# A change to a kernel

A Trainium2 kernel in raw Bass for eight cores. Each change is traced through the code before it is run; then its result is given, and at the end why.

## The inputs

From the reference program:

~~~python
kernel_name = 'mk_seq_postln_d1_jaxref_1024_2b0b7f'
~~~

The reference program's inputs, by name, type and shape, before any split over the cores:

~~~text
L0_attn_x: float32 [4, 4096, 1024]
L0_attn_W_in: float32 [1024, 3072]
L0_attn_b_in: float32 [3072]
L0_attn_k0: float32 [1, 1024, 128]
L0_attn_k1: float32 [1, 1024, 128]
L0_attn_gamma: float32 [1024]
L0_attn_beta: float32 [1024]
L0_attn_W_out: float32 [1024, 1024]
L0_attn_b_out: float32 [1024]
L0_ffn_norm1_w: float32 [1024]
L0_ffn_w1: float32 [4096, 1024]
L0_ffn_act_scale: float32 [1]
L0_ffn_act_bias: float32 [1]
L0_ffn_norm2_w: float32 [4096]
L0_ffn_w2: float32 [1024, 4096]
~~~

## The kernel

This version passes the check below. Parts that the changes do not touch are left out, as marked.

~~~python
import numpy as np
import ml_dtypes
import concourse.bass as bass
import concourse.mybir as mybir
from concourse.bass_utils import run_bass_kernel_spmd
F32 = mybir.dt.float32
BF16 = mybir.dt.bfloat16
F16 = mybir.dt.float16
F8 = mybir.dt.float8e4
OP = mybir.AluOpType
ACT = mybir.ActivationFunctionType
AX = mybir.AxisListType.X
BFnp = ml_dtypes.bfloat16
D = 1024
OPROJ = 3072
HID = 4096
KS = 128
TILE = 128
NHALO = 2
NT = 16
NALL = NHALO + NT
NWELEM = float(HID * D)
_TRIG_NAMES = ("wf1a", "wf1b", "wf2a", "wf2b", "winv1", "nwinv1", "winv2",
               "mc", "mi", "mb")
def _phase_pair(phase_int, sgn):
    P = np.mod(phase_int, 256).astype(np.int64)
    S = np.asarray(sgn, np.float64).copy()
    quarter = (P % 64 == 0)
    v0 = np.select([P == 0, P == 64, P == 128, P == 192], [0.0, 1.0, 0.0, -1.0])
    S = np.where(quarter, S * v0, S)
    P = np.where(quarter, 64, P)
    return P.astype(np.float32), S.astype(np.float32)
def _host_consts():
    N = 256
# ... lines 35 to 37 left out
    def put(name, phase, sgn):
        P, S = _phase_pair(phase, np.broadcast_to(np.asarray(sgn, np.float64),
                                                  P0.shape))
        c["P_" + name] = P
        c["SGN_" + name] = S
# ... lines 43 to 75 left out
_CONST_SPECS = (("trig_p", [128, 1280], BF16), ("trig_s", [128, 1280], BF16),
                ("ones_sq", [128, 128], F32))
_ENGS = ("tensor", "vector", "scalar", "gpsimd", "sync")
_DMA_LANES = {"DS": 12, "DQ": 12}
_SEMS = (("T", "V", "S", "Q")
         + tuple(f"DS{i}" for i in range(_DMA_LANES["DS"]))
         + tuple(f"DQ{i}" for i in range(_DMA_LANES["DQ"])))
_INC = {"tensor": "T", "vector": "V", "scalar": "S", "gpsimd": "Q"}
class Sch:
    def __init__(self):
        self.ops = {e: [] for e in _ENGS}
        self.cnt = {s: 0 for s in _SEMS}
        self.lane = {"DS": 0, "DQ": 0}
    @staticmethod
    def _flat(toks):
        out = []
        def rec(d):
            if not d:
                return
            if isinstance(d, tuple) and len(d) == 2 and isinstance(d[0], str):
                out.append(d)
                return
            for x in d:
                rec(x)
        rec(tuple(toks))
        return tuple(out)
    def op(self, eng, fn, after=(), inc=True):
        sem = _INC[eng] if inc else None
        if sem:
            self.cnt[sem] += 1
        self.ops[eng].append((fn, self._flat(after), sem, 1))
        return (sem, self.cnt[sem]) if sem else None
    def dma(self, eng, out, in_, after=(), **kw):
        q = "DQ" if eng == "gpsimd" else "DS"
        sem = f"{q}{self.lane[q]}"
        self.lane[q] = (self.lane[q] + 1) % _DMA_LANES[q]
        after = self._flat(after)
        if self.cnt[sem] > 0:
            after = after + ((sem, self.cnt[sem]),)
        self.cnt[sem] += 16
        self.ops[eng].append((lambda e: e.dma_start(out=out, in_=in_, **kw), after, sem, 16))
        return (sem, self.cnt[sem])
    def everything(self):
        return tuple((s, v) for s, v in self.cnt.items() if v > 0)
    def replay(self, eng_name, e, sems):
        waited = {}
        for fn, after, sem, by in self.ops[eng_name]:
            need = {}
            for s, v in after:
                if waited.get(s, 0) < v:
                    waited[s] = v
                    need[s] = v
            need = list(need.items())
            for s, v in need[:-1]:
                e.wait_ge(sems[s], v)
            inst = fn(e)
            if need:
                inst.wait_op(sems[need[-1][0]], need[-1][1], "sem-ge")
            if sem:
                inst.then_inc(sems[sem], by)
class Arena:
    def __init__(self, nc):
        self.nc = nc
        self.base = (nc.sbuf_base + 31) // 32 * 32
        self.total = nc.sbuf_top - self.base
        self.cur = 0
    def alloc(self, name, shape, dtype):
        per_part = int(np.prod(shape[1:])) * mybir.dt.size(dtype)
        off = (self.cur + 31) // 32 * 32
        self.cur = off + per_part
        assert self.cur <= self.total, \
            f"SBUF arena overflow at {name}: {self.cur} > {self.total}"
        return self.nc.alloc_sbuf_tensor_at(name, shape, dtype,
                                            offset=self.base + off)
def build_nc():
    nc = bass.Bass("TRN2", target_bir_lowering=False)
    dram = {}
    def din(name, shape, dtype=F32):
        dram[name] = nc.dram_tensor(name, shape, dtype, kind="ExternalInput").ap()
        return dram[name]
# ... lines 156 to 159 left out
    b_in = din("b_in", [1, OPROJ])
# ... lines 161 to 173 left out
    out_d = nc.dram_tensor("out", [NT * TILE, D], F32, kind="ExternalOutput").ap()
    sc_xp = nc.dram_tensor("sc_xp", [NT * TILE, D], BF16, kind="Internal").ap()
    ar = Arena(nc)
    A = ar.alloc
    ones_sq = A("ones_sq", [128, 128], F32)
    trig = A("trig", [128, 7 * 128], BF16)
    hm_s = A("hm_s", [128, NHALO], F32)
    cc = A("cc", [128, 4], F32)
    asab = A("asab", [128, 2], F32)
    wsum = [A(f"wsum{i}", [128, 32], F32) for i in range(2)]
    wq = [A(f"wq{i}", [128, 4], F32) for i in range(2)]
    ln = {p: A("ln" + p, [128, 5 * NALL], F32) for p in "12"}
    xp_t = [A("xp0", [128, D], BF16)]
    stat = A("stat", [128, 8 * NT], F32)
    ch = A("ch", [128, 8 * 2 * NT], F32)
    mv3 = A("mv3", [128, 5 * NT], F32)
    bnst = A("bnst", [128, 24], F32)
    ss2 = A("ss2", [128, 4 * NT], F32)
    am2 = A("am2", [128, 4 * NT], F32)
    stg = [A(f"stg{i}", [128, 1024], F32) for i in range(3)]
    stg7 = A("stg7", [128, 1024], F32)
    o_wq1 = ar.cur
    wq1 = A("wq1", [128, 8 * HID], F8)
    o_wq2 = ar.cur
    wq2a = A("wq2a", [128, 16 * D], F8)
    o_free = ar.cur
    Wg = [A(f"Wg{g}", [128, 8 * D], BF16) for g in range(3)]
    Wo = A("Wo", [128, 8 * D], BF16)
    o_K = ar.cur
    Ktab = [[A(f"K{k}{n}", [128, D], BF16) for n in "CIB"] for k in range(2)]
    o_beff = ar.cur
    beff = [A(f"beff{g}", [128, D], BF16) for g in range(3)]
    bo = A("bo", [128, D], BF16)
    o_xr = ar.cur
    xr = [A(f"xr{i}", [128, D], F32) for i in range(4)]
    o_xn = ar.cur
    xn = [A(f"xn{i}", [128, D], BF16) for i in range(2)]
    xnT = [A(f"xnT{i}", [128, D], BF16) for i in range(3)]
    o_v = ar.cur
    v_b = [A(f"v{i}", [128, D], BF16) for i in range(2)]
    x1_b = A("x1b", [128, D], BF16)
    o_x2 = ar.cur
    x2_b = A("x2b", [128, D], BF16)
    o_y1 = ar.cur
    y1 = [A(f"y1_{i}", [128, D], BF16) for i in range(2)]
    y2 = A("y2", [128, D], BF16)
    y2T = A("y2T", [128, D], BF16)
    Pb = [A(f"Pb{i}", [128, D], BF16) for i in range(4)]
    xpo = A("xpo", [128, D], BF16)
    ar.cur = o_wq1
    wst = [A(f"wst{i}", [128, D], F32) for i in range(8)]
    ar.cur = o_wq2
    stg += [A(f"stg{i}", [128, 1024], F32) for i in range(3, 7)] + [stg7]
    ar.cur = o_free + 8 * D * 2
    tg = [A(f"tg{i}", [128, 1280], BF16) for i in range(2)]
    tg += [A(f"tg{i}", [128, 1280], F32) for i in range(2, 5)]
    ar.cur = o_x2
    trigk = A("trigk", [128, 3 * 128], F32)
    gamma_s = A("gamma_s", [128, 8], F32)
    beta_s = A("beta_s", [128, 8], F32)
    assert ar.cur <= o_x2 + D * 2
    ar.cur = o_free
    wq2b = A("wq2b", [128, 16 * D], F8)
    ar.cur = o_free + 8 * D
    t1 = [A("t1_0", [128, D], F32)]
    sqj = [A("sqj0", [128, D], BF16)]
    q16 = [A("q16_0", [128, D], F16)]
    assert ar.cur == o_free + 8 * D * 2
    t1.append(A("t1_1", [128, D], F32))
    sqj.append(A("sqj1", [128, D], BF16))
    q16 += [A(f"q16_{i}", [128, D], F16) for i in (1, 2)]
    xp_t += [A(f"xp{i}", [128, D], BF16) for i in (1, 2)]
    xq2o = [A("xq2o0", [128, D], BF16)]
    assert ar.cur == o_free + 16 * D * 2
    nw2r = A("nw2r", [128, HID], BF16)
    xq2o.append(A("xq2o1", [128, D], BF16))
    xq1T1 = A("xq1T1", [128, D], BF16)
    assert ar.cur <= o_free + 24 * D * 2
    ar.cur = o_K
    t2f = {2: A("t2f2", [128, D], F32)}
    ar.cur = o_K + 3 * D * 2
    t2f[3] = A("t2f3", [128, D], F32)
    ar.cur = o_beff
    t2f[0], t2f[1] = (A(f"t2f{i}", [128, D], F32) for i in range(2))
    ar.cur = o_xr + 2 * D * 4
    r1s = [A(f"r1s{i}", [128, D], F32) for i in range(2)]
    ar.cur = o_xn
    xq1 = A("xq1", [128, D], BF16)
    xq1T = [A("xq1T0", [128, D], BF16), xq1T1]
    nw1r = A("nw1r", [128, D], BF16)
    ar.cur = o_v
    xq2T = [A(f"xq2T{i}", [128, D], BF16) for i in range(4)]
    assert ar.cur == o_y1
    out_t = A("outb", [128, D], F32)
    sch = Sch()
    op, dma = sch.op, sch.dma
    from contextlib import ExitStack
    ctx = ExitStack()
    ps = [ctx.enter_context(nc.psum_tensor(f"ps{i}", [128, 1024], F32)) for i in range(4)]
    sems = {s: ctx.enter_context(nc.semaphore("sem_" + s)) for s in _SEMS}
    free = {}
    F = free.get
    turn = [0, 1, 2, 3]
    def rot():
        i = turn.pop(0)
        turn.append(i)
        return i, F(f"ps{i}")
    def half(i, h):
        return ps[i][:, h * 512:(h + 1) * 512]
    def act(out, in_, func, after=(), **kw):
        return op("scalar", lambda e: e.activation(out, in_, func, **kw), after)
    def tt(out, a, b, o, after=()):
        return op("vector", lambda e: e.tensor_tensor(out, a, b, o), after)
    def ts(out, a, s1, s2, o0, o1=None, after=()):
        if o1 is None:
            return op("vector", lambda e: e.tensor_scalar(out, a, s1, None, o0), after)
        return op("vector", lambda e: e.tensor_scalar(out, a, s1, s2, o0, o1), after)
    def stt(out, a, s, b, o0, o1, after=()):
        return op("vector", lambda e: e.scalar_tensor_tensor(out, a, s, b, o0, o1), after)
    def table(sid, after=()):
        op("scalar", lambda e: e.add_instruction(mybir.InstLoadActFuncSet(
            name=nc.get_next_instruction_name(), act_func_set_id=sid, ins=[], outs=[])),
           after, inc=False)
    from concourse.hw_specs import get_activation_tables
    sin_set = log_set = None
    for _i, _funcs in enumerate(get_activation_tables(nc.m.arch).values()):
        fs = set(_funcs)
        if sin_set is None and ACT.Sin in fs:
            sin_set = _i
        if log_set is None and {ACT.Identity, ACT.Square, ACT.Relu, ACT.Abs, ACT.Sign,
                                ACT.Ln, ACT.Exp}.issubset(fs):
            log_set = _i
    MAGIC = 12582912.0
    tok_c = None
    for i, val in enumerate((1e-5, 1e-8, -MAGIC)):
        tok_c = op("vector", (lambda i, val: lambda e: e.memset(cc[:, i:i + 1], val))(i, val))
    eps5, eps8, nmagic = (cc[:, i:i + 1] for i in range(3))
    def xsrc(j):
        return x_halo[j * TILE:(j + 1) * TILE, :] if j < NHALO else \
            x_own[(j - NHALO) * TILE:(j - NHALO + 1) * TILE, :]
    tok_x, tok_ln1, tok_xn, tok_xnT, tok_xadd = {}, {}, {}, {}, {}
    tok_v, tok_x1, tok_x2, tok_y1, tok_y2, tok_y2T = {}, {}, {}, {}, {}, {}
    tok_r, tok_ln2, tok_st, out_ps = {}, {}, {}, {}
    def xload(j):
        tok_x[j] = dma("sync", xr[j % 4][:], xsrc(j), (F(f"xr{j % 4}"),))
    tok_tp = dma("sync", tg[0][:], dram["c_trig_p"])
    tok_ts = dma("sync", tg[1][:], dram["c_trig_s"])
    tok_bt = dma("sync", beta_s[:], beta_t)
    tok_gm = dma("sync", gamma_s[:], gamma_t)
    tok_kT = [dma("sync", stg[3 + k_][:], kT_d[k_]) for k_ in range(2)]
    xload(0)
    xload(1)
    tok_ones = dma("sync", ones_sq[:], dram["c_ones_sq"])
    acc = stg[5:8]
    tok_bin = []
    for g in range(3):
        z = op("vector", (lambda g: lambda e: e.memset(acc[g][:], 0.0))(g))
        tok_bin.append(dma("sync", acc[g][0:1, :], b_in[:, g * D:(g + 1) * D], (z,)))
    tok_hm = dma("sync", hm_s[:], hm)
    tok_wst = [None] * 24
    def wst_load(p, after=()):
        g, c = divmod(p, 8)
        tok_wst[p] = dma("gpsimd", wst[p % 8][:],
                         W_in[c * 128:(c + 1) * 128, g * D:(g + 1) * D], after)
    for p in range(8):
# ... lines 339 to 345 left out
    def trig_sin():
        tP, tA, tB, tC = (tg[i][:] for i in (0, 2, 3, 4))
        k = ts(tA, tP, _chi, None, OP.mult, after=(tok_tp,))
        k = stt(tB, tP, _clo, tA, OP.mult, OP.add, (k,))
        k = ts(tA, tP, 128.5, None, OP.is_gt, after=(k,))
        k = stt(tC, tA, -_thi, tB, OP.mult, OP.add, (k,))
        k = stt(tB, tA, -_tlo, tC, OP.mult, OP.add, (k,))
        tok_trig["s"] = act(tC, tB, ACT.Sin, (k,))
        table(log_set)
    def trig_signs():
        k = tok_trig["s"]
        tok_trig["k"] = tt(trigk[:], tg[4][:, 896:1280], tg[1][:, 896:1280], OP.mult, (k, tok_ts))
        tok_trig["f"] = tt(trig[:], tg[4][:, 0:896], tg[1][:, 0:896], OP.mult)
        free["tg"] = tok_trig["f"]
    wf = {n: trig[:, i * 128:(i + 1) * 128] for i, n in enumerate(_TRIG_NAMES[:7])}
    km = [trigk[:, i * 128:(i + 1) * 128] for i in range(3)]
    def rsqrt(tmp, dst, src, n, eps, after):
        a = act(tmp, src, ACT.Ln, (after, tok_c), scale=1.0 / n, bias=eps)
        return act(dst, tmp, ACT.Exp, (a,), scale=-0.5)
    def ln_stats(pre, j, buf, sink, after):
        nmu, sq, lv, rs, nmr = (ln[pre][:, 5 * j + i:5 * j + i + 1] for i in range(5))
        a = act(sink[:], buf[:], ACT.Identity, after, scale=-1.0 / D, accum_out=nmu)
        b = act(sink[:], buf[:], ACT.Square, (a,), bias=nmu, accum_out=sq)
        b = rsqrt(lv, rs, sq, D, eps5, b)
        return act(nmr, nmu, ACT.Identity, (b,), scale=rs)
    def ln_norm(pre, j, buf, dst, tok):
        rs, nmr = ln[pre][:, 5 * j + 3:5 * j + 4], ln[pre][:, 5 * j + 4:5 * j + 5]
        return act(dst[:], buf[:], ACT.Identity, (tok,), scale=rs, bias=nmr)
    def ln1(j):
        t = ln_stats("1", j, xr[j % 4], xn[j % 2], (tok_x[j], F(f"xn{j % 2}")))
        tok_xn[j] = ln_norm("1", j, xr[j % 4], xn[j % 2], t)
        if j < NHALO:
            free[f"xr{j % 4}"] = tok_xn[j]
        tok_xnT[j] = dma("sync", xnT[j % 3][:].rearrange("p (j r) -> p j r", j=8), xn[j % 2][:],
                         (tok_xn[j], F(f"xnT{j % 3}")), transpose=True)
        free[f"xn{j % 2}"] = tok_xnT[j]
    tok_wg = [None] * 3
    tok_beff = [None] * 3
    tok_cast, tok_acc = [None] * 24, [None] * 24
    def refill(p):
        if p + 8 < 24 and tok_cast[p] and tok_acc[p]:
            wst_load(p + 8, (tok_cast[p], tok_acc[p]))
    def cast(p):
        g, c = divmod(p, 8)
        tok_cast[p] = tok_wg[g] = act(
            Wg[g][:, c * D:(c + 1) * D], wst[p % 8][:], ACT.Identity,
            (tok_wst[p], tok_gm, F("tg") if g else None), scale=gamma_s[:, c:c + 1])
        refill(p)
    def beta_sum(p):
        g, c = divmod(p, 8)
        w = wst[p % 8]
        tok_acc[p] = stt(acc[g][:], w[:], beta_s[:, c:c + 1], acc[g][:], OP.mult, OP.add,
                         (tok_wst[p], tok_acc[p - 1] if c else (tok_bt, tok_bin[g])))
        refill(p)
    def bias(g):
        i, fr = rot()
        mm = None
        for h in range(2):
            mm = op("tensor", (lambda h: lambda e: e.matmul(
                half(i, h), ones_sq[:], acc[g][:, h * 512:(h + 1) * 512], start=True,
                stop=True))(h), (fr, tok_acc[8 * g + 7], tok_ones), inc=(h == 1))
        tok_beff[g] = act(beff[g][:], ps[i][:], ACT.Identity, (mm,))
        free[f"ps{i}"] = tok_beff[g]
        free[f"stg{5 + g}"] = mm
        if g == 2:
            free["wst"] = (tok_cast[23], tok_acc[23])
            free["x2"] = (tok_K[0], tok_K[1], tok_cast[23], tok_acc[23])
    tok_K = [None, None]
    def filter_part(k_, n):
        i, fr = rot()
        mm = None
        for h in range(2):
            mm = op("tensor", (lambda h: lambda e: e.matmul(
                half(i, h), km[n], stg[3 + k_][:, h * 512:(h + 1) * 512],
                start=True, stop=True))(h), (fr, tok_trig["k"], tok_kT[k_]), inc=(h == 1))
        tok_K[k_] = op("vector", lambda e: e.tensor_copy(Ktab[k_][n][:], ps[i][:]), (mm,))
        free[f"ps{i}"] = tok_K[k_]
        free[f"stg{3 + k_}"] = mm
    def project(j, g):
        i, fr = rot()
        mm = None
        for h in range(2):
            for c in range(8):
                mm = op("tensor", (lambda h, c: lambda e: e.matmul(
                    half(i, h), xnT[j % 3][:, c * 128:(c + 1) * 128],
                    Wg[g][:, c * D + h * 512:c * D + (h + 1) * 512],
                    start=(c == 0), stop=(c == 7)))(h, c),
                    (tok_xnT[j], tok_wg[g], fr) if h == 0 and c == 0 else (),
                    inc=(h == 1 and c == 7))
        if g == (2 if j >= 2 else j):
            free[f"xnT{j % 3}"] = mm
        return i, mm
    v_ps = {}
    def proj_v(j, out=True):
        v_ps[j] = project(j, 0)
        if j == NALL - 1:
            free["Wg0"] = free["sqj0"] = free["t1_0"] = free["q16_0"] = v_ps[j][1]
        if out:
            proj_v_out(j)
    def proj_v_out(j):
        i, mm = v_ps[j]
        dst = v_b[j % 2]
        t = tt(dst[:], ps[i][:], beff[0][:], OP.add, (mm, tok_beff[0], F(f"v{j % 2}")))
        free[f"ps{i}"] = t
        if j < NHALO:
            t = ts(dst[:], dst[:], hm_s[:, j:j + 1], None, OP.mult, after=(t, tok_hm))
        tok_v[j] = t
    def proj_gate(j, g):
        i, mm = project(j, g)
        dst = (x1_b, x2_b)[g - 1]
        t = tt(dst[:], ps[i][:], beff[g][:], OP.add, (mm, tok_beff[g], F(f"x{g}")))
        free[f"ps{i}"] = t
        (tok_x1, tok_x2)[g - 1][j] = t
        if j == NALL - 1:
            seam(g, mm, t)
    def conv_fwd(k_, prev, cur, tp, tc):
        banks = []
        for a, b in (("wf1a", "wf1b"), ("wf2a", "wf2b")):
            i, fr = rot()
            mm = None
            for h in range(2):
                s = slice(h * 512, (h + 1) * 512)
                op("tensor", (lambda a, i, h, s: lambda e: e.matmul(
                    half(i, h), wf[a], prev[:, s], start=True, stop=False))(a, i, h, s),
                    (fr, tp, tok_trig["f"]), inc=False)
                mm = op("tensor", (lambda b, i, h, s: lambda e: e.matmul(
                    half(i, h), wf[b], cur[:, s], start=False, stop=True))(b, i, h, s),
                    (tc,), inc=(h == 1))
            banks.append((i, mm))
        return banks
    def conv_prod(k_, banks):
        toks = []
        for n, (re, tab) in enumerate(((0, 0), (0, 1), (1, 1), (1, 2))):
            i, mm = banks[re]
            toks.append(tt(Pb[n][:], ps[i][:], Ktab[k_][tab][:], OP.mult,
                           (mm, tok_K[k_], F(f"Pb{n}"))))
            free[f"ps{i}"] = toks[-1]
        free[f"K{k_}"] = toks[-1]
        return toks
    def conv_inv(toks):
        i, fr = rot()
        mm = None
        for n, w in enumerate(("winv1", "winv2", "nwinv1", "winv2")):
            for h in range(2):
                s = slice(h * 512, (h + 1) * 512)
                mm = op("tensor", (lambda n, w, h, s: lambda e: e.matmul(
                    half(i, h), wf[w], Pb[n][:, s], start=(n == 0), stop=(n == 3),
                    skip_group_check=True))(n, w, h, s),
                    (fr, toks[n]), inc=(n == 3 and h == 1))
        for n in range(4):
            free[f"Pb{n}"] = mm
        return i, mm
    def gate1(j, i, mm):
        tok_y1[j] = tt(y1[j % 2][:], ps[i][:], x1_b[:], OP.mult,
                       (mm, tok_x1[j], F(f"y1_{j % 2}")))
        free[f"ps{i}"] = tok_y1[j]
        free["x1"] = tok_y1[j]
    def gate2(j, i, mm):
        tok_y2[j] = tt(y2[:], ps[i][:], x2_b[:], OP.mult, (mm, tok_x2[j], F("y2")))
        free[f"ps{i}"] = tok_y2[j]
        free["x2"] = tok_y2[j]
        tok_y2T[j] = dma("sync", y2T[:].rearrange("p (j r) -> p j r", j=8), y2[:],
                         (tok_y2[j], F("y2T")), transpose=True)
        free["y2"] = tok_y2T[j]
    def project_out(j):
        i, fr = rot()
        mm = None
        for h in range(2):
            for c in range(8):
                mm = op("tensor", (lambda h, c: lambda e: e.matmul(
                    half(i, h), y2T[:, c * 128:(c + 1) * 128],
                    Wo[:, c * D + h * 512:c * D + (h + 1) * 512],
                    start=(c == 0), stop=(c == 7)))(h, c),
                    (tok_y2T[j], tok_wo, fr) if h == 0 and c == 0 else (),
                    inc=(h == 1 and c == 7))
        free["y2T"] = mm
        out_ps[j] = (i, mm)
    def residual(j):
        i, mm = out_ps[j]
        b = xr[j % 4]
        tok_r[j] = stt(b[:], b[:], 2.0, ps[i][:], OP.mult, OP.add, (mm, tok_xadd[j]))
        free[f"ps{i}"] = tok_r[j]
    def w_piece(w, n):
        if w == 0:
            c, dc = divmod(n, 8)
            return (w1_t[dc * 128:(dc + 1) * 128, c * 1024:(c + 1) * 1024],
                    wq1[:, dc * HID + c * 1024:dc * HID + (c + 1) * 1024])
        return (w2_t[n * 128:(n + 1) * 128, :],
                (wq2a, wq2b)[n // 16][:, (n % 16) * D:(n % 16 + 1) * D])
    jobs = [("sum", 0, n) for n in range(32)] + [("sum", 1, n) for n in range(8)]
    for n in range(24):
        jobs += [("round", 0, n), ("sum", 1, 8 + n)]
    jobs += [("round", 0, n) for n in range(24, 32)]
    jobs += [("round", 1, n) for n in range(32)]
    jbuf = [k % 8 for k in range(96)]
    for n in range(32):
        may = [0, 1, 2, 7] + [b for b in (4, 5, 6) if n < 4 * (b - 3)]
        jbuf.append(min(may, key=lambda b: max([-1] + [k for k, x in enumerate(jbuf) if x == b])))
    jnext = [None] * 128
    first = []
    seen = {}
    for k_, b_ in enumerate(jbuf):
        if b_ in seen:
            jnext[seen[b_]] = k_
        else:
            first.append(k_)
        seen[b_] = k_
    jload = [None] * 128
    tok_wsum = [[None] * 32, [None] * 32]
    tok_wqd = {}
    tok_scale = [None, None]
    njob = [0]
    def job_load(k_):
        kind, w, n = jobs[k_]
        b = jbuf[k_]
        jload[k_] = dma("gpsimd", stg[b][:], w_piece(w, n)[0], (F(f"stg{b}"),))
    tok_u = {}
    def whole(k_):
        kind, w, n = jobs[k_]
        if kind == "round" and k_ not in tok_u:
            assert tok_scale[w]
            b = stg[jbuf[k_]]
            tok_u[k_] = op("gpsimd", lambda e: e.tensor_scalar(
                b[:], b[:], wq[w][:, 1:2], MAGIC, OP.mult, OP.add), (jload[k_], tok_scale[w]))
    def work(count):
        for k_ in range(njob[0], min(128, njob[0] + count)):
            kind, w, n = jobs[k_]
            b = stg[jbuf[k_]]
            whole(k_)
            if k_ + 1 < 128:
                whole(k_ + 1)
            if kind == "sum":
                t = act(b[:], b[:], ACT.Abs, (jload[k_],), accum_out=wsum[w][:, n:n + 1])
                tok_wsum[w][n] = t
            else:
                dst = w_piece(w, n)[1]
                over = free["wst"] if w == 0 else F(f"stg{3 + n // 4}") if n < 16 else \
                    free["Wg0"] if n < 24 else free["q1_0"]
                t = act(dst, b[:], ACT.Sign, (tok_u[k_], tok_c, over), bias=nmagic,
                        saturate=False)
                tok_wqd[w, n] = t
            free[f"stg{jbuf[k_]}"] = t
            if jnext[k_] is not None:
                job_load(jnext[k_])
        njob[0] = min(128, njob[0] + count)
    def mean_a(w):
        free[f"tot{w}"] = op("vector", lambda e: e.reduce_sum(
            wq[w][:, 0:1], wsum[w][:], axis=AX), tuple(tok_wsum[w]))
    def mean_b(w):
        i, fr = rot()
        mm = op("tensor", lambda e: e.matmul(ps[i][:, 0:1], ones_sq[:], wq[w][:, 0:1],
                                             start=True, stop=True), (fr, free[f"tot{w}"]))
        t = ts(wq[w][:, 2:3], ps[i][:, 0:1], 1.0 / NWELEM, 1e-5, OP.mult, OP.max, (mm,))
        free[f"ps{i}"] = t
        tok_scale[w] = op("vector", lambda e: e.reciprocal(wq[w][:, 1:2], wq[w][:, 2:3]), (t,))
    def wdone(w):
        return tuple(tok_wqd[w, n] for n in range(32))
    def col(buf, n, t, i):
        return buf[:, n * t + i:n * t + i + 1]
    def round_to(dst, src, m_col, toks, h=None):
        if h is None:
            h = 1 + n16[0] % 2
            n16[0] += 1
        a = ts(q16[h][:], src, m_col, 1536.0, OP.mult, OP.add, (toks, F(f"q16_{h}")))
        free[f"q16_{h}"] = b = ts(dst[0][:], q16[h][:], -1536.0, None, OP.add,
                                  after=(a, F(dst[1])))
        return a, b
    def scales(t, pre, amax, w, rs_tok, amax_tok):
        lv, rs, c, ic, m, kk = (col(ch, 8, 2 * t + pre, i) for i in range(6))
        cts = ts(c, amax, rs, 1e-5, OP.mult, OP.max, (rs_tok, amax_tok))
        a = op("vector", lambda e: e.reciprocal(ic, c), (cts,))
        tm = ts(m, ic, rs, 127.0, OP.mult, OP.mult, (a,))
        tk = ts(kk, c, wq[w][:, 2:3], 1.0 / 127.0, OP.mult, OP.mult)
        return {"m": m, "tm": tm, "k": kk, "tk": tk}
# ... lines 620 to 622 left out
    def xp_load(t):
        U[t] = {"ld": dma("sync", xp_t[t % 3][:], sc_xp[t * TILE:(t + 1) * TILE, :],
                          (F(f"xp{t % 3}"), tok_st[t + NHALO]))}
    def quant1_act(t):
        d = U[t]
        k = min(t, 1)
        ss = col(stat, 8, t, 0)
        d["sq"] = free[f"sqj{k}"] = act(sqj[k][:], xp_t[t % 3][:], ACT.Square,
                                        (d["ld"], F(f"sqj{k}")), accum_out=ss)
        d["rs"] = rsqrt(col(ch, 8, 2 * t, 0), col(ch, 8, 2 * t, 1), ss, D, eps8, d["sq"])
    def quant1_dve(t):
        d = U[t]
        k = min(t, 1)
        am = col(stat, 8, t, 1)
        b = tt(t1[k][:], xp_t[t % 3][:], nw1r[:], OP.mult, (d["ld"], tok_nw1[0], F(f"t1_{k}")))
        c = op("vector", lambda e: e.reduce_max(am, t1[k][:], axis=AX,
                                                apply_absolute_value=True), (b,))
        d.update(scales(t, 0, am, 0, d["rs"], c))
        free[f"t1_{k}"], q = round_to((xq1, "xq1"), t1[k][:], d["m"], (d["tm"], b),
                                      0 if t == 0 else None)
        if t == 0:
            free["q1_0"] = (d["sq"], q)
        d["xT"] = dma("sync", xq1T[t % 2][:].rearrange("p (j r) -> p j r", j=8), xq1[:],
                      (q, F(f"xq1T{t % 2}")), transpose=True)
        free["xq1"] = d["xT"]
    def quant1(t):
        quant1_act(t)
        quant1_dve(t)
    def up_mm(t, c, i):
        d = U[t]
        mm = None
        for h in range(2):
            for dc in range(8):
                o = dc * HID + c * 1024 + h * 512
                mm = op("tensor", (lambda dc, h, o: lambda e: e.matmul(
                    half(i, h), xq1T[t % 2][:, dc * 128:(dc + 1) * 128], wq1[:, o:o + 512],
                    start=(dc == 0), stop=(dc == 7)))(dc, h, o),
                    (d["xT"], F(f"ps{i}"), wdone(0) if t == 0 and c == 0 else None)
                    if h == 0 and dc == 0 else (), inc=(h == 1 and dc == 7))
        if c == 3:
            free[f"xq1T{t % 2}"] = mm
        d[c] = (i, mm)
    def up_act(t, c):
        d = U[t]
        i, mm = d[c]
        r = r1s[c % 2]
        free[f"ps{i}"] = a = act(r[:], ps[i][:], ACT.Relu, (mm, d["tk"], F(f"r1s{c % 2}")),
                                 scale=d["k"])
        a = act(r[:], r[:], ACT.Square, (a,))
        a = act(t2f[c][:], r[:], ACT.Identity, (a, tok_as, tok_ab, F(f"t2f{c}")),
                scale=asab[:, 0:1], bias=asab[:, 1:2])
        a = act(sqj[1][:], t2f[c][:], ACT.Square, (a, F("sqj1")), accum_out=col(ss2, 4, t, c))
        free["sqj1"] = a
        d["a", c] = a
    def up_dve(t, c):
        a = U[t]["a", c]
        b = tt(t2f[c][:], t2f[c][:], nw2r[:, c * 1024:(c + 1) * 1024], OP.mult, (a, tok_nw2[0]))
        m = op("vector", lambda e: e.reduce_max(col(am2, 4, t, c), t2f[c][:], axis=AX,
                                                apply_absolute_value=True), (b,))
        e_ = Dn.setdefault(t, {"ss": [], "t": [], "am": [], "xT": []})
        e_["ss"].append(a)
        e_["t"].append(b)
        e_["am"].append(m)
    def up(t, c, i):
        up_mm(t, c, i)
        up_act(t, c)
        up_dve(t, c)
    def quant2(t):
        d = Dn[t]
        ss, am = col(stat, 8, t, 2), col(stat, 8, t, 3)
        a = op("vector", lambda e: e.reduce_sum(ss, ss2[:, 4 * t:4 * t + 4], axis=AX),
               tuple(d["ss"]))
        b = op("vector", lambda e: e.reduce_max(am, am2[:, 4 * t:4 * t + 4], axis=AX),
               tuple(d["am"]))
        a = rsqrt(col(ch, 8, 2 * t + 1, 0), col(ch, 8, 2 * t + 1, 1), ss, HID, eps8, a)
        d.update(scales(t, 1, am, 1, a, b))
    def round2(t, c):
        d = Dn[t]
        o = xq2o[c % 2]
        free[f"t2f{c}"], q = round_to((o, f"xq2o{c % 2}"), t2f[c][:], d["m"], (d["tm"], d["t"][c]))
        x = dma("sync", xq2T[c][:].rearrange("p (j r) -> p j r", j=8), o[:],
                (q, F(f"xq2T{c}")), transpose=True)
        free[f"xq2o{c % 2}"] = x
        d["xT"].append(x)
# ... lines 707 to 709 left out
        mm = None
# ... lines 711 to 722 left out
    def add_stats(t):
        d = Dn[t]
        i = 2 + t % 2
        a = stt(out_t[:], ps[i][:], d["k"], xp_t[t % 3][:], OP.mult, OP.add,
                (d["mm"], d["tk"], F("outb")))
        free[f"ps{i}"] = a
        free[f"xp{t % 3}"] = a
        bs = bnst[:, 12 * (t % 2):12 * (t % 2) + 12]
        for h in range(2):
            b = op("vector", (lambda h: lambda e: e.bn_stats(
                bs[:, h * 6:(h + 1) * 6], out_t[:, h * 512:(h + 1) * 512]))(h), (a,))
        b = op("vector", lambda e: e.bn_aggr(mv3[:, 5 * t:5 * t + 2], bs), (b,))
        d["mv"] = ts(mv3[:, 5 * t:5 * t + 1], mv3[:, 5 * t:5 * t + 1], -1.0, None, OP.mult,
                     after=(b,))
    def norm(t):
        nmu, var, lv, rs, nmr = (col(mv3, 5, t, i) for i in range(5))
        a = rsqrt(lv, rs, var, 1, eps5, Dn[t]["mv"])
        a = act(nmr, nmu, ACT.Identity, (a,), scale=rs)
        a = act(out_t[:], out_t[:], ACT.Identity, (a,), bias=nmr, scale=rs)
        free["outb"] = dma("sync", out_d[t * TILE:(t + 1) * TILE, :], out_t[:], (a,))
    def seam(g, mm, t):
        for b in (("t1_1", "sqj1", "q16_1", "q16_2", "xp1", "xp2", "xq2o0") if g == 1 else
                  ("xq2o1", "xq1T1")):
            free[b] = mm
        if g == 2:
            tok_nw2.append(dma("gpsimd", nw2r[:], nw2_r[0, :].partition_broadcast(128), (mm,)))
            free["t2f0"] = free["t2f1"] = (t, tok_xadd[NALL - 1])
    def ln2(j):
        t = ln_stats("2", j, xr[j % 4], xpo, (tok_r[j], F("xpo")))
        t = ln_norm("2", j, xr[j % 4], xpo, t)
        free[f"xr{j % 4}"] = t
        if j + 4 < NALL:
            xload(j + 4)
        tok_st[j] = dma("sync", sc_xp[(j - NHALO) * TILE:(j - NHALO + 1) * TILE, :], xpo[:], (t,))
        free["xpo"] = tok_st[j]
    def first_fwd(i):
        f1 = conv_fwd(0, v_b[(i - 1) % 2], v_b[i % 2], tok_v[i - 1], tok_v[i])
        free[f"v{(i + 1) % 2}"] = free["v"] = f1[1][1]
        return conv_prod(0, f1)
    def first_inv(i, p1):
        gate1(i, *conv_inv(p1))
    def bias_out(j):
        tok_xadd[j] = op("gpsimd", lambda e: e.tensor_tensor(
            xr[j % 4][:], xr[j % 4][:], bo[:], OP.add), (tok_xn[j], tok_boh))
    def step(i, w_a=0, w_b=0, mean=None):
        c2 = NHALO <= i - 1 < NALL
        c1 = i < NALL
        if c2:
            f2 = conv_fwd(1, y1[(i - 2) % 2], y1[(i - 1) % 2], tok_y1[i - 2], tok_y1[i - 1])
            free[f"y1_{i % 2}"] = f2[1][1]
        if i < NALL and NHALO <= i - 2:
            residual(i - 2)
        if mean is not None:
            mean_a(mean)
        if c2:
            p2 = conv_prod(1, f2)
        if i >= NALL and i - 2 < NALL:
            if i == NALL:
                up_dve(0, 0)
            residual(i - 2)
        if c1:
            proj_gate(i, 1)
        if i == NALL - 2:
            xp_load(0)
            tok_nw1.append(dma("gpsimd", nw1r[:], nw1_r[0, :].partition_broadcast(128),
                               (F("xnT0"),)))
        if i == NALL - 1:
            xp_load(1)
        if mean is not None:
            mean_b(mean)
        if i == NALL:
            up_mm(0, 1, rot()[0])
        if c2:
            gate2(i - 1, *conv_inv(p2))
        if i == NALL:
            quant1_dve(1)
            free["r1s1"] = F("xr3")
            free["t2f3"] = F("K1")
            up_act(0, 1)
            up_dve(0, 1)
            up_mm(0, 2, rot()[0])
            up_mm(0, 3, rot()[0])
        if NHALO <= i - 2 < NALL:
            ln2(i - 2)
        elif i == 3:
            xload(5)
        if i == NALL - 1:
            quant1_act(1)
        work(w_a)
        if i + 2 < NALL:
            ln1(i + 2)
        if c1:
            proj_gate(i, 2)
            p1 = first_fwd(i)
        if i + 1 < NALL:
            proj_v(i + 1)
        elif i == NALL - 1:
            free["r1s0"] = F("xr2")
            free["t2f2"] = F("K0")
            up_mm(0, 0, rot()[0])
            up_act(0, 0)
        if i == NALL - 2:
            quant1_act(0)
        work(w_b)
        if c1:
            first_inv(i, p1)
        if i + 1 < NALL:
            bias_out(i + 1)
        if i == NALL - 2:
            quant1_dve(0)
        elif i == NALL:
            up_act(0, 2)
            up_act(0, 3)
            up_dve(0, 2)
            up_dve(0, 3)
        if c2:
            project_out(i - 1)
    tok_nw1 = []
    def both(*ps_):
        for p in ps_:
            cast(p)
            beta_sum(p)
    table(sin_set)
    cast(0)
    cast(1)
    trig_sin()
    beta_sum(0)
    beta_sum(1)
    trig_signs()
    filter_part(0, 0)
    both(2)
    filter_part(0, 1)
    ln1(0)
    both(3)
    filter_part(0, 2)
    both(4)
    filter_part(1, 0)
    ln1(1)
    both(5)
    filter_part(1, 1)
    both(6)
    filter_part(1, 2)
    both(7)
    xload(2)
    xload(3)
    proj_v(0, False)
    proj_v(1, False)
    bias(0)
    both(8, 9)
    proj_v_out(0)
    proj_v_out(1)
    both(10)
    ln1(2)
    both(11, 12)
    p1 = first_fwd(1)
    xload(4)
    both(13, 14)
    proj_v(2)
    both(15)
    ln1(3)
    bias(1)
    proj_gate(1, 1)
    both(16, 17)
    first_inv(1, p1)
    proj_gate(2, 1)
    both(18, 19)
    p1 = first_fwd(2)
    both(20, 21)
    proj_v(3)
    both(22, 23)
    ln1(4)
    first_inv(2, p1)
    for k_ in first[:4]:
        job_load(k_)
    tok_bo = dma("gpsimd", bo[:], b_out[0, :].partition_broadcast(128))
    tok_as = dma("sync", asab[:, 0:1], as_i[0, :].partition_broadcast(128))
    tok_ab = dma("sync", asab[:, 1:2], ab_i[0, :].partition_broadcast(128))
    tok_wo = tuple(dma("gpsimd", Wo[:, c * D:(c + 1) * D], W_out[c * 128:(c + 1) * 128, :])
                   for c in range(8))
    bias(2)
    proj_gate(2, 2)
    work(4)
    tok_boh = ts(bo[:], bo[:], 0.5, None, OP.mult, after=(tok_bo,))
    bias_out(2)
    bias_out(3)
    for k_ in first[4:]:
        job_load(k_)
    done_sum = [False, False]
    for i in range(3, NALL + 2):
        mean = None
        for w, last in ((0, 31), (1, 87)):
            if njob[0] > last and not done_sum[w]:
                mean, done_sum[w] = w, True
        if i <= 15:
            step(i, *((6, 2) if mean is None else (3, 5)), mean)
        elif i == 16:
            step(i, 4, 6, mean)
        elif i == 17:
            step(i, 3, 4, mean)
        elif i == 18:
            step(i, 3, 0, mean)
        else:
            step(i, 0, 0, mean)
    assert njob[0] == 128 and all(done_sum)
    for c in range(2):
        free[f"xq2T{c}"] = free["v"]
    free["xq2T2"], free["xq2T3"] = free["x1"], free["x2"]
    free["outb"] = (F("y1_0"), F("y1_1"))
    for s in range(1, NT + 2):
# ... lines 932 to 937 left out
            add_stats(o)
        if t + 1 < NT:
            xp_load(t + 1)
        if t < NT:
            up(t, 0, 0)
            up(t, 1, 1)
        if 0 <= o < NT:
            norm(o)
        if 0 <= p < NT:
            down(p, 0)
            round2(p, 3)
        if t + 1 < NT:
            quant1(t + 1)
# ... lines 951 to 960 left out
    with nc.Block() as block:
        @block.sync
        def _(e):
            sch.replay("sync", e, sems)
            for s, v in final:
                e.wait_ge(sems[s], v)
        @block.tensor
        def _(e):
            sch.replay("tensor", e, sems)
        @block.vector
        def _(e):
            sch.replay("vector", e, sems)
        @block.scalar
        def _(e):
            sch.replay("scalar", e, sems)
        @block.gpsimd
        def _(e):
            sch.replay("gpsimd", e, sems)
    ctx.close()
    return nc
def kernel(L0_attn_x, L0_attn_W_in, L0_attn_b_in, L0_attn_k0, L0_attn_k1,
# ... lines 982 to 985 left out
    B, T, _ = x.shape
# ... lines 987 to 1032 left out
~~~

## The check

Each version is built for the chip and then run in the instruction-level simulator with its race detector on. The run must end, and the outputs must be finite and agree with the reference within bounds. A version can fail by a data race, a semaphore race, a deadlock, NaN or inf, wrong values, a read of memory that it has not written, or a refusal by the build. The simulator fills memory that was never written with NaN and refuses most reads of bytes that still belong to an earlier tile. The race detector takes semaphore waits and drains, with what follows from them, as order. Queue order serves between TensorE's matmuls and transposes, except in the row-tile case below; on another engine it does not order a compute instruction's write after an earlier compute instruction's read, whatever the distance. It also counts as data races, when nothing orders them, two engines on one PSUM bank and 32-partition quadrant, reads included; two matmuls from different row tiles of one tiling mode into one bank and quadrant; and two Pool instructions in which different Q7 cores both read or both write the same 16 partitions, the cores being counted from each operand's start partition. A wait on an engine's compute instruction covers its earlier compute instructions. Most reads of SBUF or PSUM bytes last written under another tensor's name are refused, padding included.

## Change 1, to the kernel above

~~~diff
--- before.py
+++ after.py
@@ -191,7 +191,6 @@
     ss2 = A("ss2", [128, 4 * NT], F32)
     am2 = A("am2", [128, 4 * NT], F32)
     stg = [A(f"stg{i}", [128, 1024], F32) for i in range(3)]
-    stg7 = A("stg7", [128, 1024], F32)
     o_wq1 = ar.cur
     wq1 = A("wq1", [128, 8 * HID], F8)
     o_wq2 = ar.cur
@@ -205,7 +204,7 @@
     beff = [A(f"beff{g}", [128, D], BF16) for g in range(3)]
     bo = A("bo", [128, D], BF16)
     o_xr = ar.cur
-    xr = [A(f"xr{i}", [128, D], F32) for i in range(4)]
+    xr = [A(f"xr{i}", [128, D], F32) for i in range(5)]
     o_xn = ar.cur
     xn = [A(f"xn{i}", [128, D], BF16) for i in range(2)]
     xnT = [A(f"xnT{i}", [128, D], BF16) for i in range(3)]
@@ -223,7 +222,7 @@
     ar.cur = o_wq1
     wst = [A(f"wst{i}", [128, D], F32) for i in range(8)]
     ar.cur = o_wq2
-    stg += [A(f"stg{i}", [128, 1024], F32) for i in range(3, 7)] + [stg7]
+    stg += [A(f"stg{i}", [128, 1024], F32) for i in range(3, 7)]
     ar.cur = o_free + 8 * D * 2
     tg = [A(f"tg{i}", [128, 1280], BF16) for i in range(2)]
     tg += [A(f"tg{i}", [128, 1280], F32) for i in range(2, 5)]
@@ -255,8 +254,12 @@
     t2f[3] = A("t2f3", [128, D], F32)
     ar.cur = o_beff
     t2f[0], t2f[1] = (A(f"t2f{i}", [128, D], F32) for i in range(2))
-    ar.cur = o_xr + 2 * D * 4
-    r1s = [A(f"r1s{i}", [128, D], F32) for i in range(2)]
+    r1s = []
+    for i, k in enumerate((4, 0)):
+        ar.cur = o_xr + k * D * 4
+        r1s.append(A(f"r1s{i}", [128, D], F32))
+    ar.cur = o_xr + 3 * D * 4
+    stg.append(A("stg7", [128, 1024], F32))
     ar.cur = o_xn
     xq1 = A("xq1", [128, D], BF16)
     xq1T = [A("xq1T0", [128, D], BF16), xq1T1]
@@ -315,20 +318,20 @@
     tok_v, tok_x1, tok_x2, tok_y1, tok_y2, tok_y2T = {}, {}, {}, {}, {}, {}
     tok_r, tok_ln2, tok_st, out_ps = {}, {}, {}, {}
     def xload(j):
-        tok_x[j] = dma("sync", xr[j % 4][:], xsrc(j), (F(f"xr{j % 4}"),))
-    tok_tp = dma("sync", tg[0][:], dram["c_trig_p"])
-    tok_ts = dma("sync", tg[1][:], dram["c_trig_s"])
+        tok_x[j] = dma("sync", xr[j % 5][:], xsrc(j), (F(f"xr{j % 5}"),))
     tok_bt = dma("sync", beta_s[:], beta_t)
     tok_gm = dma("sync", gamma_s[:], gamma_t)
+    tok_tp = dma("sync", tg[0][:], dram["c_trig_p"])
+    acc = (stg[0], stg[5], stg[6])
+    tok_bin = []
+    for g in range(3):
+        z = op("vector", (lambda g: lambda e: e.memset(acc[g][:], 0.0))(g))
+        tok_bin.append(dma("sync", acc[g][0:1, :], b_in[:, g * D:(g + 1) * D], (z,)))
+    tok_ts = dma("sync", tg[1][:], dram["c_trig_s"])
     tok_kT = [dma("sync", stg[3 + k_][:], kT_d[k_]) for k_ in range(2)]
     xload(0)
     xload(1)
     tok_ones = dma("sync", ones_sq[:], dram["c_ones_sq"])
-    acc = stg[5:8]
-    tok_bin = []
-    for g in range(3):
-        z = op("vector", (lambda g: lambda e: e.memset(acc[g][:], 0.0))(g))
-        tok_bin.append(dma("sync", acc[g][0:1, :], b_in[:, g * D:(g + 1) * D], (z,)))
     tok_hm = dma("sync", hm_s[:], hm)
     tok_wst = [None] * 24
     def wst_load(p, after=()):
@@ -362,21 +365,25 @@
     def rsqrt(tmp, dst, src, n, eps, after):
         a = act(tmp, src, ACT.Ln, (after, tok_c), scale=1.0 / n, bias=eps)
         return act(dst, tmp, ACT.Exp, (a,), scale=-0.5)
-    def ln_stats(pre, j, buf, sink, after):
+    def ln_parts(pre, j, buf, dst, sink, after):
         nmu, sq, lv, rs, nmr = (ln[pre][:, 5 * j + i:5 * j + i + 1] for i in range(5))
         a = act(sink[:], buf[:], ACT.Identity, after, scale=-1.0 / D, accum_out=nmu)
+        yield
         b = act(sink[:], buf[:], ACT.Square, (a,), bias=nmu, accum_out=sq)
+        yield
         b = rsqrt(lv, rs, sq, D, eps5, b)
-        return act(nmr, nmu, ACT.Identity, (b,), scale=rs)
-    def ln_norm(pre, j, buf, dst, tok):
-        rs, nmr = ln[pre][:, 5 * j + 3:5 * j + 4], ln[pre][:, 5 * j + 4:5 * j + 5]
-        return act(dst[:], buf[:], ACT.Identity, (tok,), scale=rs, bias=nmr)
-    def ln1(j):
-        t = ln_stats("1", j, xr[j % 4], xn[j % 2], (tok_x[j], F(f"xn{j % 2}")))
-        tok_xn[j] = ln_norm("1", j, xr[j % 4], xn[j % 2], t)
+        b = act(nmr, nmu, ACT.Identity, (b,), scale=rs)
+        yield act(dst[:], buf[:], ACT.Identity, (b,), scale=rs, bias=nmr)
+    def ln1(j, between=(0, 0)):
+        x, n, T = xr[j % 5], xn[j % 2], xnT[j % 3]
+        parts = ln_parts("1", j, x, n, n, (tok_x[j], F(f"xn{j % 2}")))
+        for k in between:
+            next(parts)
+            work(k)
+        tok_xn[j] = next(parts)
         if j < NHALO:
-            free[f"xr{j % 4}"] = tok_xn[j]
-        tok_xnT[j] = dma("sync", xnT[j % 3][:].rearrange("p (j r) -> p j r", j=8), xn[j % 2][:],
+            free[f"xr{j % 5}"] = tok_xn[j]
+        tok_xnT[j] = dma("sync", T[:].rearrange("p (j r) -> p j r", j=8), n[:],
                          (tok_xn[j], F(f"xnT{j % 3}")), transpose=True)
         free[f"xn{j % 2}"] = tok_xnT[j]
     tok_wg = [None] * 3
@@ -394,8 +401,9 @@
     def beta_sum(p):
         g, c = divmod(p, 8)
         w = wst[p % 8]
-        tok_acc[p] = stt(acc[g][:], w[:], beta_s[:, c:c + 1], acc[g][:], OP.mult, OP.add,
-                         (tok_wst[p], tok_acc[p - 1] if c else (tok_bt, tok_bin[g])))
+        tok_acc[p] = op("gpsimd" if g == 2 else "vector", lambda e: e.scalar_tensor_tensor(
+            acc[g][:], w[:], beta_s[:, c:c + 1], acc[g][:], OP.mult, OP.add),
+            (tok_wst[p], tok_acc[p - 1] if c else (tok_bt, tok_bin[g])))
         refill(p)
     def bias(g):
         i, fr = rot()
@@ -406,7 +414,7 @@
                 stop=True))(h), (fr, tok_acc[8 * g + 7], tok_ones), inc=(h == 1))
         tok_beff[g] = act(beff[g][:], ps[i][:], ACT.Identity, (mm,))
         free[f"ps{i}"] = tok_beff[g]
-        free[f"stg{5 + g}"] = mm
+        free[f"stg{(0, 5, 6)[g]}"] = mm
         if g == 2:
             free["wst"] = (tok_cast[23], tok_acc[23])
             free["x2"] = (tok_K[0], tok_K[1], tok_cast[23], tok_acc[23])
@@ -418,7 +426,7 @@
             mm = op("tensor", (lambda h: lambda e: e.matmul(
                 half(i, h), km[n], stg[3 + k_][:, h * 512:(h + 1) * 512],
                 start=True, stop=True))(h), (fr, tok_trig["k"], tok_kT[k_]), inc=(h == 1))
-        tok_K[k_] = op("vector", lambda e: e.tensor_copy(Ktab[k_][n][:], ps[i][:]), (mm,))
+        tok_K[k_] = act(Ktab[k_][n][:], ps[i][:], ACT.Identity, (mm,))
         free[f"ps{i}"] = tok_K[k_]
         free[f"stg{3 + k_}"] = mm
     def project(j, g):
@@ -522,7 +530,7 @@
         out_ps[j] = (i, mm)
     def residual(j):
         i, mm = out_ps[j]
-        b = xr[j % 4]
+        b = xr[j % 5]
         tok_r[j] = stt(b[:], b[:], 2.0, ps[i][:], OP.mult, OP.add, (mm, tok_xadd[j]))
         free[f"ps{i}"] = tok_r[j]
     def w_piece(w, n):
@@ -537,9 +545,10 @@
         jobs += [("round", 0, n), ("sum", 1, 8 + n)]
     jobs += [("round", 0, n) for n in range(24, 32)]
     jobs += [("round", 1, n) for n in range(32)]
-    jbuf = [k % 8 for k in range(96)]
+    ring = (1, 2, 3, 4, 0, 5, 6)
+    jbuf = [ring[k % 7] for k in range(96)]
     for n in range(32):
-        may = [0, 1, 2, 7] + [b for b in (4, 5, 6) if n < 4 * (b - 3)]
+        may = [0, 1, 2] + ([7] if n >= 16 else []) + [b for b in (4, 5, 6) if n < 4 * (b - 3)]
         jbuf.append(min(may, key=lambda b: max([-1] + [k for k, x in enumerate(jbuf) if x == b])))
     jnext = [None] * 128
     first = []
@@ -747,12 +756,15 @@
         if g == 2:
             tok_nw2.append(dma("gpsimd", nw2r[:], nw2_r[0, :].partition_broadcast(128), (mm,)))
             free["t2f0"] = free["t2f1"] = (t, tok_xadd[NALL - 1])
-    def ln2(j):
-        t = ln_stats("2", j, xr[j % 4], xpo, (tok_r[j], F("xpo")))
-        t = ln_norm("2", j, xr[j % 4], xpo, t)
-        free[f"xr{j % 4}"] = t
-        if j + 4 < NALL:
-            xload(j + 4)
+    def ln2(j, between=(0, 0)):
+        b = xr[j % 5]
+        parts = ln_parts("2", j, b, xpo, xpo, (tok_r[j], F("xpo")))
+        for k in between:
+            next(parts)
+            work(k)
+        free[f"xr{j % 5}"] = t = next(parts)
+        if j + 5 < NALL:
+            xload(j + 5)
         tok_st[j] = dma("sync", sc_xp[(j - NHALO) * TILE:(j - NHALO + 1) * TILE, :], xpo[:], (t,))
         free["xpo"] = tok_st[j]
     def first_fwd(i):
@@ -763,80 +775,81 @@
         gate1(i, *conv_inv(p1))
     def bias_out(j):
         tok_xadd[j] = op("gpsimd", lambda e: e.tensor_tensor(
-            xr[j % 4][:], xr[j % 4][:], bo[:], OP.add), (tok_xn[j], tok_boh))
-    def step(i, w_a=0, w_b=0, mean=None):
-        c2 = NHALO <= i - 1 < NALL
-        c1 = i < NALL
-        if c2:
-            f2 = conv_fwd(1, y1[(i - 2) % 2], y1[(i - 1) % 2], tok_y1[i - 2], tok_y1[i - 1])
-            free[f"y1_{i % 2}"] = f2[1][1]
-        if i < NALL and NHALO <= i - 2:
+            xr[j % 5][:], xr[j % 5][:], bo[:], OP.add), (tok_xn[j], tok_boh))
+    def step(i, mean=None):
+        f2 = conv_fwd(1, y1[(i - 2) % 2], y1[(i - 1) % 2], tok_y1[i - 2], tok_y1[i - 1])
+        free[f"y1_{i % 2}"] = f2[1][1]
+        if NHALO <= i - 2:
             residual(i - 2)
         if mean is not None:
             mean_a(mean)
-        if c2:
-            p2 = conv_prod(1, f2)
-        if i >= NALL and i - 2 < NALL:
-            if i == NALL:
-                up_dve(0, 0)
-            residual(i - 2)
-        if c1:
-            proj_gate(i, 1)
+        p2 = conv_prod(1, f2)
+        proj_gate(i, 1)
+        if mean is not None:
+            mean_b(mean)
         if i == NALL - 2:
             xp_load(0)
             tok_nw1.append(dma("gpsimd", nw1r[:], nw1_r[0, :].partition_broadcast(128),
                                (F("xnT0"),)))
+            free["stg7"] = F("xr3")
         if i == NALL - 1:
             xp_load(1)
-        if mean is not None:
-            mean_b(mean)
-        if i == NALL:
-            up_mm(0, 1, rot()[0])
-        if c2:
-            gate2(i - 1, *conv_inv(p2))
-        if i == NALL:
-            quant1_dve(1)
-            free["r1s1"] = F("xr3")
-            free["t2f3"] = F("K1")
-            up_act(0, 1)
-            up_dve(0, 1)
-            up_mm(0, 2, rot()[0])
-            up_mm(0, 3, rot()[0])
-        if NHALO <= i - 2 < NALL:
-            ln2(i - 2)
-        elif i == 3:
-            xload(5)
-        if i == NALL - 1:
-            quant1_act(1)
-        work(w_a)
+        gate2(i - 1, *conv_inv(p2))
+        if NHALO <= i - 2:
+            ln2(i - 2, (1, 1))
+        else:
+            work(2)
+        work(2)
         if i + 2 < NALL:
-            ln1(i + 2)
-        if c1:
-            proj_gate(i, 2)
-            p1 = first_fwd(i)
+            ln1(i + 2, (1, 1))
+        proj_gate(i, 2)
+        p1 = first_fwd(i)
         if i + 1 < NALL:
             proj_v(i + 1)
-        elif i == NALL - 1:
-            free["r1s0"] = F("xr2")
+            if i == NALL - 2:
+                quant1_act(0)
+                for k_ in first_late:
+                    job_load(k_)
+                work(6)
+            else:
+                work(2)
+        else:
+            free["r1s0"] = F("xr4")
+            free["r1s1"] = F("xr0")
             free["t2f2"] = F("K0")
             up_mm(0, 0, rot()[0])
+            quant1_act(1)
             up_act(0, 0)
-        if i == NALL - 2:
-            quant1_act(0)
-        work(w_b)
-        if c1:
-            first_inv(i, p1)
+            work(3)
+        first_inv(i, p1)
         if i + 1 < NALL:
             bias_out(i + 1)
         if i == NALL - 2:
             quant1_dve(0)
-        elif i == NALL:
-            up_act(0, 2)
-            up_act(0, 3)
-            up_dve(0, 2)
-            up_dve(0, 3)
-        if c2:
-            project_out(i - 1)
+        project_out(i - 1)
+    def last_step():
+        i = NALL
+        f2 = conv_fwd(1, y1[(i - 2) % 2], y1[(i - 1) % 2], tok_y1[i - 2], tok_y1[i - 1])
+        free[f"y1_{i % 2}"] = f2[1][1]
+        residual(i - 2)
+        p2 = conv_prod(1, f2)
+        free["t2f3"] = F("K1")
+        up_mm(0, 1, rot()[0])
+        up_act(0, 1)
+        gate2(i - 1, *conv_inv(p2))
+        quant1_dve(1)
+        up_dve(0, 0)
+        ln2(i - 2)
+        up_mm(0, 2, rot()[0])
+        up_act(0, 2)
+        up_dve(0, 1)
+        up_mm(0, 3, rot()[0])
+        up_act(0, 3)
+        project_out(i - 1)
+        work(3)
+        residual(i - 1)
+        up_dve(0, 2)
+        up_dve(0, 3)
     tok_nw1 = []
     def both(*ps_):
         for p in ps_:
@@ -853,44 +866,48 @@
     both(2)
     filter_part(0, 1)
     ln1(0)
+    xload(2)
     both(3)
     filter_part(0, 2)
     both(4)
     filter_part(1, 0)
     ln1(1)
+    xload(3)
     both(5)
     filter_part(1, 1)
     both(6)
     filter_part(1, 2)
     both(7)
-    xload(2)
-    xload(3)
     proj_v(0, False)
     proj_v(1, False)
     bias(0)
-    both(8, 9)
+    both(8)
     proj_v_out(0)
     proj_v_out(1)
-    both(10)
+    both(9)
     ln1(2)
-    both(11, 12)
+    xload(4)
+    both(10, 11)
     p1 = first_fwd(1)
-    xload(4)
-    both(13, 14)
+    both(12, 13)
     proj_v(2)
-    both(15)
     ln1(3)
+    xload(5)
+    xload(6)
+    both(14, 15)
     bias(1)
     proj_gate(1, 1)
-    both(16, 17)
+    cast(16)
+    cast(17)
     first_inv(1, p1)
     proj_gate(2, 1)
-    both(18, 19)
+    cast(18)
+    cast(19)
+    ln1(4)
     p1 = first_fwd(2)
-    both(20, 21)
     proj_v(3)
-    both(22, 23)
-    ln1(4)
+    for p in range(20, 24):
+        cast(p)
     first_inv(2, p1)
     for k_ in first[:4]:
         job_load(k_)
@@ -899,30 +916,25 @@
     tok_ab = dma("sync", asab[:, 1:2], ab_i[0, :].partition_broadcast(128))
     tok_wo = tuple(dma("gpsimd", Wo[:, c * D:(c + 1) * D], W_out[c * 128:(c + 1) * 128, :])
                    for c in range(8))
+    for p in range(16, 24):
+        beta_sum(p)
     bias(2)
     proj_gate(2, 2)
     work(4)
     tok_boh = ts(bo[:], bo[:], 0.5, None, OP.mult, after=(tok_bo,))
     bias_out(2)
     bias_out(3)
-    for k_ in first[4:]:
+    first_late = [k_ for k_ in first if jbuf[k_] == 7]
+    for k_ in [k_ for k_ in first[4:] if k_ not in first_late]:
         job_load(k_)
     done_sum = [False, False]
-    for i in range(3, NALL + 2):
+    for i in range(3, NALL):
         mean = None
         for w, last in ((0, 31), (1, 87)):
             if njob[0] > last and not done_sum[w]:
                 mean, done_sum[w] = w, True
-        if i <= 15:
-            step(i, *((6, 2) if mean is None else (3, 5)), mean)
-        elif i == 16:
-            step(i, 4, 6, mean)
-        elif i == 17:
-            step(i, 3, 4, mean)
-        elif i == 18:
-            step(i, 3, 0, mean)
-        else:
-            step(i, 0, 0, mean)
+        step(i, mean)
+    last_step()
     assert njob[0] == 128 and all(done_sum)
     for c in range(2):
         free[f"xq2T{c}"] = free["v"]
@@ -941,6 +953,8 @@
         if t < NT:
             up(t, 0, 0)
             up(t, 1, 1)
+        if s == 1:
+            ln2(NALL - 1)
         if 0 <= o < NT:
             norm(o)
         if 0 <= p < NT:
~~~

### Trace

**1. The diff, hunk by hunk.**
- SBUF: the standalone `stg7` goes and `xr` grows to five. `r1s0` lies over `xr4`, `r1s1` over `xr0`, and `stg7` over `xr3`.
- Prologue: DMA order changes and `acc` is `(stg[0], stg[5], stg[6])`.
- `ln_parts` is a generator, and `ln1`/`ln2` call `work` between parts.
- `beta_sum` runs on Pool for g=2. `filter_part` evacuates by ACT.
- The job ring is `(1,2,3,4,0,5,6)`, and `stg7` is used only from n >= 16.
- `step` is rebuilt, `last_step` added, `first_late` delays one load, and `ln2(NALL - 1)` moves to s == 1.

**2. Space and order of `stg`.** Removing `stg7` frees 4096 B per partition and the fifth `xr` takes 4096 B. The total is unchanged, and later offsets keep their relative distances, so `assert ar.cur == o_y1` holds. The list is built 0..2, then 3..6, then `stg.append(A("stg7", ...))`, so index 7 is `stg7`.

**3. Does `acc[0] = stg0` clash with the ring?** Jobs 0..6 use buffers 1,2,3,4,0,5,6. `first[:4]` loads buffers 1,2,3,4 before `bias(2)`. Buffers 3 and 4 wait for `free[f"stg{3 + k_}"] = mm`, while 1 and 2 are unused before. Buffers 0, 5 and 6 are loaded after `bias(2)`, each behind `free[f"stg{(0, 5, 6)[g]}"] = mm`. Those lines close it.

**4. `xr` with five slots.** `xload(2..4)` fill fresh slots. `xload(5)` follows `ln1(0)`, which sets `free["xr0"]`, and `xload(6)` follows `ln1(1)`. `ln2(2)` in step 4 loads tile 7 into `xr2`, and `ln1(7)` comes in step 5. The last refill is `ln2(12)` loading 17 into `xr2`. Slot 3 last holds tile 13, whose `ln2(13)` is in step 15. `r1s0` waits for `ln2(14)`, and `r1s1` for `ln2(15)`, traced in the same step 17 before `free["r1s1"] = F("xr0")`. No overlap is open there.

**5. `beta_sum` for g=2 on Pool.** The operands are SBUF only. Each op waits for `tok_acc[p - 1]`, or for `tok_bt` and `tok_bin[2]`. Reuse of `beta_s` bytes by `x2_b` waits for `tok_acc[23]` through `free["x2"]`. The Trainium skill does not say whether Pool takes this opcode, and no printed line refuses it.

**6. `filter_part` on ACT.** `act(Ktab..., ps[i][:], ACT.Identity, (mm,))` reads fp32 PSUM and writes bf16 SBUF, legal for ScalarE. `conv_prod` waits on `tok_K[k_]`, the last ACT token of the table, which covers the earlier ones.

**7. Which job first uses `stg7`?** Jobs 0..31 are sums, 32..39 sums, 40..87 pairs, 88..95 rounds, 96..127 rounds of w=1. After 96 entries the last uses are stg5:89, stg6:90, stg1:91, stg2:92, stg3:93, stg4:94, stg0:95, and none for 7. At n=0 the minimum gives 5. For n=12..15 the choices are 2, 0, 1, 2. At n=16, `may` gains 7, whose key is -1, so `jbuf[112]` is 7. Job 112 is thus in `first`, and `first_late = [112]`. Its `jload[112]` stays `None` until `first_late` is loaded in step 16.

**8. Job counts by hand.** `work(4)` gives njob=4.
- Step 3: `work(2)`, `work(2)`, `ln1(5, (1, 1))`, and `work(2)` after `proj_v` add 8, giving 12.
- Step 4: `ln2(2, (1, 1))`, `work(2)`, `ln1(6, (1, 1))`, `work(2)` also add 8.
- Step 15 is the last with `ln1`, since 17 < 18. Thirteen steps add 104, so njob=108 entering step 16.
- Step 16: `ln2(14, (1, 1))` runs 108 and 109. The following `work(2)` runs 110 and 111, and `ln1(18)` is skipped. After `proj_v(17)` comes `for k_ in first_late: job_load(k_)`, then `work(6)` from 112.
- Step 17 adds 2+2+3, giving 125, and `last_step` adds 3, giving 128. The assertion on njob passes.

The scales are ready: step 7 starts at 36 (>31), and round 40 comes later in that step. Step 14 starts at 92 (>87), before round 96. The assertion in `whole` holds.

**9. Is the load ahead of every use?** For job 112 itself it is. But `work` also does `if k_ + 1 < 128: whole(k_ + 1)`. At k_=111, in the `work(2)` before the late load, this calls `whole(112)`. Its kind is "round", and 112 is not in `tok_u`. It emits Pool `tensor_scalar(b[:], b[:], wq[w][:, 1:2], MAGIC, ...)` on `stg7` after `(jload[k_], tok_scale[w])` = `(None, tok_scale[1])`. `_flat` drops `None` silently, so no builder error arises and no DMA precedes the op. Later `whole(112)` does nothing, as `tok_u[112]` exists.

**10. What does that Pool instruction meet?** The bytes are those of `xr3`, last written by `residual(13)` on `VectorE` under the name `xr3`. No write under the name `stg7` exists yet. Could it race with `ln2(13)` reading `xr3`? The job after 108 on stg2 is 111, and `job_load(111)` sits earlier on the Pool queue, waiting for the ACT token of job 108. That token covers `ln2(13)`, which waited on `tok_r[13]`. So the access is ordered after `xr3`'s users, and its read simply finds another tensor's data.

**11. What follows it?** The late DMA into `stg7` waits only for `F("stg7") = F("xr3")`, an ACT token. It does not wait for the Pool op, so a write-write race is also present. The Sign for 112 waits for `tok_u[112]` and not for `jload[112]`, so it races with the load, and `wq2b` would get wrong codes. Both are later than the Pool read: the DMA stands behind that op in the Pool queue.

**12. Remaining places.** `wq2a` is overwritten at n < 16 behind `F(f"stg{3 + n // 4}")`, and `n < 4 * (b - 3)` keeps buffers 4..6 out by then. `last_step` keeps `free["t2f3"] = F("K1")` after `conv_prod(1, f2)`. `ln2(17)` at s == 1 reads `xr2`, which neither `r1s` nor `stg7` covers. `down` and parts of the final loop are left out.

**13. Weighing.** The lookahead at job 111 touches job 112's buffer before its load is even issued, certain on every schedule. The first event should be a Pool read through `stg7` of bytes still belonging to `xr3`. The unordered DMA write and wrong rounded weights come after it. The forecast is a refused stale read, with a data race as the nearest alternative.

Verdict before the run: it reads memory that it has not written, or goes out of bounds (chance of passing: 3 in 100).

### Result

The version was refused by the build.

~~~text
ValueError: I-6313: Engine Pool is invalid for TensorScalarPtr instruction. Must be DVE. A scalar_tensor_tensor runs only on the Vector engine (DVE), and the compiler refuses the program. Use nc.vector.scalar_tensor_tensor
  line 990, in build_nc: @block.gpsimd
  line 992, in _: sch.replay("gpsimd", e, sems)
  line 131, in replay: inst = fn(e)
  line 404, in <lambda>: tok_acc[p] = op("gpsimd" if g == 2 else "vector", lambda e: e.scalar_tensor_tensor(
~~~

## Trying a fix

The message I-6313 says that `scalar_tensor_tensor`, built as TensorScalarPtr, is invalid on engine Pool and runs only on the Vector engine. Its frame at line 404 is `beta_sum`, where the change selects `"gpsimd" if g == 2 else "vector"`; pieces 16 to 23 thus reach Pool, and replaying that queue meets the refusal. The engine choice must return to `"vector"`; the deferred calls before `bias(2)` can stay. `whole` uses `tensor_scalar`, a different call. Steps 7 to 11 of the trace also found a fault that the refusal hides: with njob at 110, `work(2)` reaches job 111 and its lookahead calls `whole(112)` while `jload[112]` is still `None`. The load has to be issued before that lookahead. The place after `free["stg7"] = F("xr3")` supplies this, since `ln2(13)` was traced in step 15.

~~~diff
--- before.py
+++ after.py
@@ -402,5 +402,5 @@
         g, c = divmod(p, 8)
         w = wst[p % 8]
-        tok_acc[p] = op("gpsimd" if g == 2 else "vector", lambda e: e.scalar_tensor_tensor(
+        tok_acc[p] = op("vector", lambda e: e.scalar_tensor_tensor(
             acc[g][:], w[:], beta_s[:, c:c + 1], acc[g][:], OP.mult, OP.add),
             (tok_wst[p], tok_acc[p - 1] if c else (tok_bt, tok_bin[g])))
@@ -793,4 +793,6 @@
                                (F("xnT0"),)))
             free["stg7"] = F("xr3")
+            for k_ in first_late:
+                job_load(k_)
         if i == NALL - 1:
             xp_load(1)
@@ -809,6 +811,4 @@
             if i == NALL - 2:
                 quant1_act(0)
-                for k_ in first_late:
-                    job_load(k_)
                 work(6)
             else:
~~~

All bias sums now run on the engine that accepts them, with the same tokens, and `jload[112]` exists before `whole(112)` asks for it. The load waits for the ACT token of `ln2(13)`, which follows the last uses of `xr3`. Job counts still end at 128 and space is unchanged. Every added wait points to an earlier traced operation, so no cycle appears. The remaining risk is an alias or order fault in the left-out tail or the moved `ln2(NALL - 1)`. Chance of passing: 83 in 100.

The patched version passed the check.

The run confirms that the build accepts the patched version and that the check finds no fault in it; it was not run on a chip. The patch cures the refusal and gives up only the Pool placement of the eight group 2 sums. Their later position stays. The two hunks that move the late load follow from the code, but no run tested them alone. By the code the load could also stand just before the `work(2)` that follows `ln2` in step 16; that place was not run.

## Why change 1 failed

The rule that decides the case comes from the message: a `scalar_tensor_tensor` runs only on the Vector engine. `Sch.op` merely stores the lambda, so the pair of engine and call is first tested in `replay`. Before the change `beta_sum` went through `stt`, which always issues on "vector".

The second fault has its own rule. `whole(k_ + 1)` runs one job ahead, and `_flat` drops a token that is `None`, so the load of a "round" job must be traced before the job in front of it; for a "sum" job `whole` does nothing. Before the change all eight buffers had their first loads traced before the `step` loop, and every later load was traced well ahead of its lookahead.

On a chip. The build refuses this version, so no program exists and nothing reaches a chip.

The trace in hindsight. Step 5 went wrong. It took up the Pool `beta_sum`, wrote that "no printed line refuses it", and closed on the absence of a rule. The legality of a new engine and opcode pair was left unproved. The printed kernel gave a warning: its helper `stt` issues only on "vector", and its printed Pool compute ops are only `tensor_scalar` and `tensor_tensor`. That is a hint, not proof.

Steps 7 to 11 describe a second fault by the code, which never ran because the build stopped first. The patched version does not have it, since the load of job 112 is traced before job 111 looks ahead.

Step 13 ranked that fault first, though a build refusal precedes any simulated access.

To carry over. When a change moves an instruction to another engine, establish that this engine takes that very opcode before tracing its operands and waits; `scalar_tensor_tensor` is Vector only. Rank a doubt about legality ahead of runtime faults, since the build comes first.
